# A change to a kernel

A Trainium2 kernel in raw Bass. Each change is traced through the code before it is run; then its result is given, and at the end why.

## The inputs

From the reference program:

~~~python
kernel_name = 'mk_sandwich_d2_jaxref_r8_255d4e'
~~~

The reference program's inputs, by name, type and shape:

~~~text
L0_attn_hidden_states: float32 [2, 1024, 256]
L0_attn_slope_rate: float32 [16, 1, 1]
L0_attn_w_qkv: float32 [6144, 256]
L0_attn_w_gate: float32 [2048, 256]
L0_attn_w_out: float32 [256, 2048]
L0_attn_norm_w: float32 [2048]
L0_ffn_gate_w: float32 [16, 256]
L0_ffn_w_gate_up: float32 [16, 256, 352]
L0_ffn_w_down: float32 [16, 176, 256]
L0_ffn_shared_gate_up: float32 [256, 704]
L0_ffn_shared_down: float32 [352, 256]
L1_attn_Wq: float32 [256, 256]
L1_attn_bq: float32 [256]
L1_attn_Wk: float32 [256, 32]
L1_attn_bk: float32 [32]
L1_attn_Wv: float32 [256, 32]
L1_attn_bv: float32 [32]
L1_attn_Wo: float32 [256, 256]
L1_attn_bo: float32 [256]
L1_ffn_w_gate_up: float32 [2048, 256]
L1_ffn_w_down: float32 [256, 1024]
~~~

## The kernel

This version passes the check below. Parts that the changes do not touch are left out, as marked.

~~~python
import math
import numpy as np
import concourse.bass as bass
from concourse import mybir
from concourse.alu_op_type import AluOpType as ALU
from contextlib import ExitStack
F32 = mybir.dt.float32
F32R = mybir.dt.float32r
BF16, F16 = mybir.dt.bfloat16, mybir.dt.float16
I32 = mybir.dt.int32
ACT = mybir.ActivationFunctionType
AX = mybir.AxisListType
P = 128
BATCH, SEQ, HID = 2, 1024, 256
TOK = BATCH * SEQ
TT = TOK // P
KT = HID // P
SEG = 512
# ... lines 19 to 24 left out
DMA = 16
# ... lines 26 to 34 left out
class Scope:
# ... lines 36 to 53 left out
    def sb(self, name, shape, dt=F32):
        if name in self.row_names:
            first, self.row_used = self.row_used, self.row_used + math.prod(shape[1:])
            part = self.row[:, first:self.row_used]
            if len(shape) == 4:
                part = part.rearrange("p (a b c) -> p a b c", a=shape[1], b=shape[2])
            return part
# ... lines 61 to 118 left out
class Norms:
# ... lines 120 to 233 left out
    def dve_first(self, dve, chain, arrived):
        at = slice(TPS, 2 * TPS)
        for j in range(TPS):
            dve.wait_ge(arrived[j], DMA)
# ... lines 238 to 304 left out
class AttentionOutput:
# ... lines 306 to 332 left out
        at = self.columns(g)
# ... lines 334 to 337 left out
        at = self.columns(g)
# ... lines 339 to 342 left out
        at = self.columns(g)
# ... lines 344 to 347 left out
        at = self.columns(g)
        act.wait_ge(self.spread_ready, g + 1)
        act.activation(self.root[:, at], self.spread[:, at], ACT.Sqrt).then_inc(self.root_ready, 1)
    def pe_turn(self, pe, g, banks):
        pe.wait_ge(self.spread_ready, g + 1)
        for half in range(2):
            for i in range(2):
                for f in range(KT):
                    at = slice((2 * half + i) * P, (2 * half + i + 1) * P)
                    last = pe.transpose(banks[half][:, i * HID + f * P:i * HID + (f + 1) * P], self.keep.acc[:, g, f, at], self.keep.ident[:])
            last.then_inc(self.back, 1)
    def act_take(self, act, g, banks):
        act.wait_ge(self.factor_ready, g + 1)
        for half in range(2):
            act.wait_ge(self.back, 2 * g + half + 1)
            for i in range(2):
                t = g * TPS + 2 * half + i
                last = act.activation(self.y[:, t, :], banks[half][:, i * HID:(i + 1) * HID], ACT.Copy, scale=self.factor[:, t:t + 1])
            last.then_inc(self.y_ready, 1)
def linear_attention(nc, keep, x, slope, w_pairs, wout_pairs, norm_w, output, after):
    with Scope(nc, "lin") as c:
# ... lines 369 to 373 left out
        two = lambda n, dt=F32: c.sb(n, [P, 2, SEG], dt)
# ... lines 375 to 384 left out
        q_mm, k_mm, v_mm, g_mm, t_mm, s_mm, d_mm, o_mm, w_mm = (sem(n + "_mm") for n in "qkvgtsdow")
# ... lines 386 to 400 left out
        def pe_pass(pe, hp, first, last_pass=False):
# ... lines 402 to 424 left out
            for seg in range(SEGS):
# ... lines 426 to 453 left out
                for b in range(2):
# ... lines 455 to 464 left out
                    last.then_inc(v_mm, 1)
# ... lines 466 to 526 left out
        HALVES = (slice(0, 512), slice(512, 1024))
# ... lines 528 to 543 left out
        def act_split(act, hp):
            act.wait_ge(raw_in, DMA * (hp + 1))
            for half in HALVES:
                act.activation(w_hi[:, :, half], raw[:, :, half], ACT.Copy).then_inc(w_hi_done, 1)
# ... lines 548 to 550 left out
        def act_pass(act, hp, first, last):
            for seg in range(SEGS):
# ... lines 553 to 561 left out
                for b in range(2):
                    act.wait_ge(v_mm, 2 * t + 1 + b)
# ... lines 564 to 623 left out
        def dve_split_half(dve, hp, n):
            dve.wait_ge(w_hi_done, 2 * hp + 1 + n)
            half = HALVES[n]
            dve.tensor_tensor(w_lo[:, :, half], raw[:, :, half], w_hi[:, :, half].bitcast(F32), ALU.subtract).then_inc(w_lo_done, 1)
# ... lines 628 to 630 left out
        def accumulate(dve, t, seg):
            for f in range(KT):
                dve.wait_ge(w_mm, 2 * t + 1 + f)
                part = keep.acc[:, seg, f, :]
                dve.tensor_tensor(part, part, bank[4 + f][:], ALU.add).then_inc(acc_sb, 1)
        def dve_pass(dve, hp, first, last, chain, norms_chain=None):
            for seg in range(SEGS):
# ... lines 638 to 658 left out
                if closing:
# ... lines 660 to 663 left out
                    after.dve_late_stats(dve, norms_chain, "y", seg - 1, lambda half: dve.wait_ge(output.y_ready, 2 * seg - 1 + half))
# ... lines 665 to 703 left out
        def pool_pass(pool, hp, first, last=False):
            for seg in range(SEGS):
# ... lines 706 to 712 left out
                part = keep.squares[:, seg * SEG:(seg + 1) * SEG]
                for a in range(2):
# ... lines 715 to 718 left out
                    pool.tensor_tensor(part, part, sq[:, a, :], ALU.add).then_inc(squares_sb, 1)
# ... lines 720 to 814 left out
class Affine:
# ... lines 816 to 821 left out
    def statistics(self, dve, chain, tiles, g, half):
        js = (2 * half, 2 * half + 1)
# ... lines 824 to 848 left out
class AddNorm:
# ... lines 850 to 854 left out
    def statistics(self, dve, chain, g, half):
        self.affine.statistics(dve, chain, self.y[:, g * TPS:(g + 1) * TPS, :], g, half)
# ... lines 857 to 870 left out
        a, at = self.affine, slice(2 * h, 2 * h + 2)
# ... lines 872 to 921 left out
class TurnNorm:
# ... lines 923 to 926 left out
    def statistics(self, dve, chain, g, half):
        self.affine.statistics(dve, chain, self.keep.x[:, g * TPS:(g + 1) * TPS, :], g, half)
# ... lines 929 to 1137 left out
def feed_forward(nc, keep, y, before, turn, fetched, out):
    with Scope(nc, "ffn") as c:
# ... lines 1140 to 1144 left out
        after = AddNorm(c, keep, "after", y, None, keep.last_added)
# ... lines 1146 to 1149 left out
        with nc.Block() as block:
# ... lines 1151 to 1179 left out
            def _(dve):
# ... lines 1181 to 1183 left out
                for half in range(2):
                    before.statistics(dve, chain, 1, half)
# ... lines 1186 to 1295 left out
        self.before, self.every = c.sb("before", [P, P], BF16), c.sb("every", [P, P], BF16)
# ... lines 1297 to 1320 left out
        made, upto, before = self.made, self.upto, self.before
# ... lines 1322 to 1413 left out
        left, one, weight = ((self.score, self.ones[:, 0], self.keep.weight1), (self.rest, self.ones[:, 1], self.keep.weight2))[n]
# ... lines 1415 to 1449 left out
        both = rest.rearrange("p (b t) e -> p b t e", b=1).broadcast_to([P, 2, TT, NE])
# ... lines 1451 to 1642 left out
def experts(nc, keep, expert_down, tokens_x, sorted_y):
    y, output, norms, w_up, w_down, gate_w, expert_up = keep.route
    with Scope(nc, "route") as c:
# ... lines 1646 to 1657 left out
        with nc.Block() as block:
# ... lines 1659 to 1688 left out
            def _(dve):
                chain = Chain(dve, own)
                norms.dve_late_stats(dve, chain, "x", L - 1)
                norms.dve_late_stats(dve, chain, "y", L, lambda half: dve.wait_ge(output.y_ready, 2 * L + half + 1))
# ... lines 1693 to 1788 left out
def moe_keep(keep, c):
# ... lines 1790 to 1795 left out
    keep.arrived = [c.sem(f"arrived{t}") for t in range(TT)]
    keep.xs_in = [c.sem(f"xs_in{b}") for b in range(4)]
    keep.k_moved = [c.sem(f"k_moved{b}") for b in range(BATCH)]
# ... lines 1799 to 1805 left out
WH, WD, WG, WIN = 16, 16, 2, 32
REP = WH // WG
STEP = WIN // 2
USED = SEQ // WIN * STEP + STEP
WPAIRS = SEQ // WIN // 2
GD = WG * WD
RR = REP // 4
class WindowWeights:
    def __init__(self, c):
# ... lines 1815 to 1818 left out
        self.bq, self.bkv = sb("bq", [P, RR]), sb("bkv", [2 * GD, 1])
        self.zero, self.arrived, self.split_hi, self.split_lo = (c.sem(n) for n in ("wkv_zero", "win_arrived", "win_split_hi", "win_split_lo"))
    def sp_load(self, sp, w):
        loads = [(self.wq[:], w["Wq"].rearrange("(k p) n -> p k n", p=P))]
        loads += [(self.wkv[:, :, n * GD:(n + 1) * GD], w[name].rearrange("(k p) n -> p k n", p=P)) for n, name in enumerate(("Wk", "Wv"))]
        loads += [(self.bkv[n * GD:(n + 1) * GD, :], w[name]) for n, name in enumerate(("bk", "bv"))]
# ... lines 1825 to 1828 left out
        for to, source in loads:
            sp.dma_start(to, source).then_inc(self.arrived, DMA)
    def pool_zero(self, pool):
        pool.memset(self.wkv[:], 0.0).then_inc(self.zero, 1)
    def act_high(self, act):
        act.wait_ge(self.arrived, self.loads * DMA)
# ... lines 1835 to 1842 left out
PER_BATCH = TT // BATCH
class GroupNorm:
# ... lines 1845 to 1858 left out
    def part(self, k, i):
# ... lines 1860 to 1876 left out
    def dve_apply(self, dve, k, tiles, done):
        dve.wait_ge(self.affine_ready[k], 1)
        for i in tiles:
            dve.tensor_scalar(self.part(k, i), self.source(k)[:, self.tiles[i], :], self.mean_var[k][:, i, 0:1], self.scale[k][:, i:i + 1],
                              ALU.subtract, ALU.mult).then_inc(done, 1)
    def act_apply(self, act, k, tiles):
        act.wait_ge(self.affine_ready[k], 2)
        for i in tiles:
            act.activation(self.part(k, i), self.source(k)[:, self.tiles[i], :], ACT.Identity,
# ... lines 1886 to 1918 left out
    def dve_x_by_tile(self, dve, chain):
        for i in range(self.n + 1):
            if i < self.n:
                dve.wait_ge(self.z_ready["y"], i + 1)
                xs = self.keep.x[:, self.tiles[i], :]
                dve.tensor_tensor(xs, xs, self.part("y", i), ALU.add).then_inc(self.added, 1)
# ... lines 1925 to 1936 left out
    def pe_turn(self, pe, banks):
        for j in range(TPS):
            self.pe_wait_x(pe, j)
            for k in range(KT):
                last = pe.transpose(banks[k][:, j * P:(j + 1) * P], self.part("x", j)[:, k * P:(k + 1) * P], self.keep.ident[:])
                if j == TPS - 1:
                    last.then_inc(self.turned, 1)
    def pe_turn_tail(self, pe, bank):
        self.pe_wait_x(pe, TPS)
        for k in range(KT):
            last = pe.transpose(bank[:, k * TAIL_ROWS:(k + 1) * TAIL_ROWS], self.part("x", TPS)[0:TAIL_ROWS, k * P:(k + 1) * P],
# ... lines 1948 to 1950 left out
        at, _ = self.columns()
# ... lines 1952 to 1960 left out
        at, _ = self.columns()
# ... lines 1962 to 1965 left out
        at = self.columns()[1]
# ... lines 1967 to 1969 left out
    keep.sorted_y = sorted_y
def window_attention(nc, keep, y, weights, before, turn, fetched, w):
    with Scope(nc, "tail") as c:
        sb = c.sb
        sorted_y = keep.sorted_y
        q3 = sb("q3", [P, RR, WPAIRS, 4, WIN])
        sb("rest_of_split", [P, 256])
        bank = c.banks(8)
        net = Swiglu(nc, c, keep, y, bank, SHARED, SHARED_EARLY, keep.shared)
        net.split_before = True
        oP = sb("oP", [P, BATCH, RR, WPAIRS * 2 * WIN])
        spare = sb("spare", [P, TPS, HID])[:]
        own, pool_own, taken = c.sem("own"), c.sem("pool_own"), c.sem("taken")
        turned = bank[6:8]
        turn.banks = turned
        RING, AHEAD = 8, 3
        got = keep.acc[:].rearrange("p s k t -> p (s k t)").rearrange("p (b r f) -> p b r f", b=2, r=RING)
        z = {"y": [spare, before.z[:, 0:1, :]], "x": [turn.z, before.z[:, 1:2, :]]}
        power, powered, table = sb("power", [P, USED_TILES]), c.sem("powered"), sb("table", [P, 1])
        zero, zero_made = sb("zero", [P, 1]), c.sem("zero_made")
        used = [GroupNorm(c, f"used{b}", keep, y, list(range(b * PER_BATCH, b * PER_BATCH + USED_TILES)), z, True, power, True, (2, 3) if b == 0 else ()) for b in range(BATCH)]
        rest = [GroupNorm(c, f"rest{b}", keep, y, list(range(b * PER_BATCH + USED_TILES, (b + 1) * PER_BATCH)), z, False, power) for b in range(BATCH)]
        ORDER = [t for group in used + rest for t in group.tiles]
        STEPS = [(g, j) for g in range(SHARED_EARLY, SEGS) for j in range(net.J)]
        arrived = keep.arrived
        wq_hi, wq_lo, wkv_hi, wkv_lo = weights.wq_hi, weights.wq_lo, weights.wkv_hi, weights.wkv_lo
        wo, bo, bq, bkv = weights.wo, weights.bo, weights.bq, weights.bkv
        qT = sb("qT", [P, BATCH, RR, USED])
        kvT = keep.squares[0:2 * GD, 0:BATCH * USED].rearrange("p (b t) -> p b t", b=BATCH)
        q2 = sb("q2", [P, REP, WPAIRS * WIN])
        k2 = keep.more.rearrange("p (h g n) -> p h g n", h=2, g=WG)
        VS = 2 * GD + 2 * WG
        v2 = sb("v2", [P, BATCH, WPAIRS, VS])
        vdup = oP[:, 1].rearrange("p r n -> p (r n)").rearrange("p (m h g k) -> p m h g k", m=WPAIRS, h=2, g=WG)
        less, prob = ([a[:, x, :] for x in range(2)] for a in (net.silu, net.h))
        pT, raw_o = [sb(f"pT{x}", [P, SEG])[:] for x in range(2)], [sb(f"raw_o{x}", [P, 4, VS])[:] for x in range(2)]
        most, inv = ([sb(f"{n}{x}", [P, SEG // WIN]) for x in range(2)] for n in ("most", "inv"))
        o = [sb(f"o{x}", [P, 4 * 2 * GD])[:] for x in range(2)]
        k_zero, v_zero, v_one = keep.k_zero, keep.v_zero, keep.v_one
        vdup_sb, oP_sb = (c.sem(n) for n in ("vdup", "oP"))
        q3_sb = [c.sem(f"q3_{n}") for n in range(BATCH * RR)]
        q_mm, kv_mm, v_mm, q_sb, kv_sb, v_sb = (c.sem(n) for n in ("q_mm", "kv_mm", "v_mm", "q_sb", "kv_sb", "v_sb"))
        s_mm, most_sb, less_sb, prob_sb, t_mm, pT_sb, o_mm, raw_o_sb, inv_sb, o_sb, y_mm, y_sb = (
            c.sem(n) for n in ("s_mm", "most", "less", "prob", "t_mm", "pT", "o_mm", "raw_o", "inv", "o", "y_mm", "y_done"))
        k_moved, q_moved = keep.k_moved, [c.sem(f"q_moved{n}") for n in range(BATCH * RR)]
        HALF = USED // 2
        JOBS = [(b, rr, mq) for b in range(BATCH) for mq in range(4) for rr in range(RR)]
        NJ, NB = len(JOBS), len(JOBS) // BATCH
        kv_bank, q_bank, v_bank, tail_bank = (bank[0:2], turned), (bank[2:4], turned), (bank[5], bank[7]), (bank[2], bank[5])
        rows = lambda b, half, n=1: slice(b * 2 * GD + half * GD, b * 2 * GD + (half + n) * GD)
        by_window = lambda a: a.rearrange("p (w k) -> p w k", k=WIN)
        spread_w = lambda a: a.rearrange("p (w o) -> p w o", o=1).broadcast_to([P, SEG // WIN, WIN])
        pair = lambda n: JOBS[n][0] * TT // 4 + JOBS[n][2]
        PARTS = (slice(0, 4), slice(4, WPAIRS))
        def arranged(n, part):
            b, rr = n // RR, n % RR
            return (q3[rows(b, 0, 2), rr, PARTS[part]].rearrange("p m r q -> p r m q"),
                    q2[rows(b, 0, 2), rr * 4:rr * 4 + 4, :].rearrange("p r (m q) -> p r m q", q=WIN)[:, :, PARTS[part], :])
        def move_q(eng, b, rr, rs):
            eng.wait_ge(q_sb, 2 * (b * RR + rr) + 2)
            for r in rs:
                for half in range(2):
                    eng.dma_start(q2[rows(b, half), rr * 4 + r, :],
                                  qT[r * GD:(r + 1) * GD, b, rr, half * STEP:half * STEP + WPAIRS * WIN]).then_inc(q_moved[b * RR + rr], DMA)
        def value_blocks(b):
            for half in range(2):
                for g in range(WG):
                    at = (half * WG + g) * WIN
                    col = half * GD + g * WD
                    yield (v2[at:at + WIN, b, :, col:col + WD],
                           v_bank[b][at:at + WIN, :].rearrange("p (m n) -> p m n", n=GD)[:, :, g * WD:(g + 1) * WD])
        with nc.Block() as block:
            @block.sync
            def _(sp):
                weights.sp_load(sp, w)
                sp.wait_ge(k_zero, 1)
                for b in range(BATCH):
                    sp.wait_ge(kv_sb, 2 * b + 2)
                    for half in range(2):
                        for g in range(WG):
# ... lines 2050 to 2062 stand in the diff
                chain = Chain(pool, pool_own)
                weights.pool_zero(pool)
                for norm in (before, turn):
                    pool.memset(norm.affine.power[:], -0.5).then_inc(norm.affine.powered, 1)
                pool.memset(zero[:], 0.0).then_inc(zero_made, 1)
                pool.memset(power[:], -0.5).then_inc(powered, 1)
                pool.wait_ge(powered, 1)
# ... lines 2070 to 2075 stand in the diff
                        pool.wait_ge(taken, n - RING + 1)
                    if n >= AHEAD:
                        pool.wait_ge(arrived[ORDER[n - AHEAD]], 2 * DMA)
                    for x, slot in enumerate((keep.slot1, keep.slot2)):
                        pool.indirect_dma_start(out=got[:, x, n % RING, :], out_offset=None, in_=sorted_y,
                                                in_offset=bass.IndirectOffsetOnAxis(ap=slot[:, t:t + 1], axis=0)).then_inc(arrived[t], DMA)
                    if n == 5:
                        a.pool_scale(pool, chain, "y")
                    if n == 6:
                        a.pool_scale(pool, chain, "x")
                c0.pool_scale(pool, chain, "y")
                for n in range(NJ):
                    pool.wait_ge(raw_o_sb, n + 1)
                    pool.wait_ge(inv_sb, n + 1)
                    if n >= 2:
                        pool.wait_ge(oP_sb, n - 1)
                    pool.tensor_tensor(o[n % 2].rearrange("p (j i d) -> p j i d", j=4, d=WD), raw_o[n % 2][:, :, 0:2 * GD].rearrange("p j (i d) -> p j i d", d=WD),
                                       inv[n % 2][:].rearrange("p (j i o) -> p j i o", j=4, o=1).broadcast_to([P, 4, 2 * WG, WD]), ALU.mult).then_inc(o_sb, 1)
                    if n == 3:
                        c1.pool_scale(pool, chain, "y")
                    if n == 4:
                        c0.add(pool)
                    if n == 5:
                        a.pool_shift_x(pool)
                    if n == 6:
                        b.pool_shift_x(pool)
                    if n == 8:
                        c1.add(pool)
                    if n == 7:
                        before.affine.scale_and_shift(pool, chain, 0)
                    if n == 11:
                        turn.affine.scale_and_shift(pool, chain, 0)
            @block.vector
            def _(dve):
                chain = Chain(dve, own)
                (a, b), (c0, c1) = used, rest
                def weigh(group, *places):
                    for i in places:
                        t = group.tiles[i]
                        n = ORDER.index(t)
                        if t // TPS >= SHARED_EARLY:
                            dve.wait_ge(net.y_sb, 2 * (t // TPS - SHARED_EARLY + 1))
                        dve.wait_ge(arrived[t], 2 * DMA)
                        chain.link(dve.scalar_tensor_tensor(y[:, t, :], got[:, 0, n % RING, :], keep.weight1[:, t:t + 1], y[:, t, :], ALU.mult, ALU.add))
                        dve.scalar_tensor_tensor(y[:, t, :], got[:, 1, n % RING, :], keep.weight2[:, t:t + 1], y[:, t, :], ALU.mult, ALU.add).then_inc(taken, 1)
                        dve.wait_ge(taken, n + 1)
                        group.dve_stats(dve, chain, "y", i)
                def arrange(n, part):
                    dve.wait_ge(q_moved[n], 8 * DMA)
                    to, source = arranged(n, part)
                    dve.tensor_copy(to, source).then_inc(q3_sb[n], 1)
                weigh(a, 0)
                net.dve_product(dve, *STEPS[0])
                weigh(a, 1, 2)
                net.dve_product(dve, *STEPS[1])
                net.dve_product(dve, *STEPS[2])
                weigh(a, 3, 4)
                a.dve_known(dve, chain, "y")
                net.dve_product(dve, *STEPS[3])
                a.dve_x_scaled(dve, chain)
                net.dve_product(dve, *STEPS[4])
                a.dve_apply(dve, "x", a.by_dve, a.z_dve)
                net.dve_product(dve, *STEPS[5])
                weights.dve_low(dve)
                a.dve_low(dve, turned)
                a.dve_low_tail(dve, tail_bank[0])
                dve.wait_ge(v_zero, 1)
                for i in range(2 * WG):
                    dve.memset(v2[i * WIN:(i + 1) * WIN, :, :, 2 * GD + i:2 * GD + i + 1], 1.0).then_inc(v_one, 1)
                weigh(b, 0, 1)
                weigh(b, 2, 3, 4)
                b.dve_known(dve, chain, "y")
                b.dve_x_scaled(dve, chain)
                for i in range(NJ + 7):
                    if i < NJ:
                        x = i % 2
                        scores = by_window(bank[x][:])
                        dve.wait_ge(s_mm, i + 1)
                        dve.tensor_reduce(most[x][:], scores, AX.X, ALU.max).then_inc(most_sb, 1)
                        dve.wait_ge(most_sb, i + 1)
                        if i >= 2:
                            dve.wait_ge(prob_sb, i - 1)
                        dve.tensor_tensor(by_window(less[x]), scores, spread_w(most[x][:]), ALU.subtract).then_inc(less_sb, 1)
                    if i == NJ - 1:
                        dve.wait_ge(a.shifted, a.n)
                        before.add(dve, 0)
# ... lines 2162 to 2169 stand in the diff
                    if 2 <= i < 5:
                        weigh(c0, i - 2)
                    if i == 4:
                        c0.dve_known(dve, chain, "y")
                    if 5 <= i < 8:
                        weigh(c1, i - 5)
                    if i == 7:
                        c1.dve_known(dve, chain, "y")
                    if 4 <= i < NJ + 4:
                        n = i - 4
                        dve.wait_ge(raw_o_sb, n + 1)
                        if n >= 2:
                            dve.wait_ge(o_sb, n - 1)
                        dve.reciprocal(inv[n % 2][:].rearrange("p (j i) -> p j i", j=4), raw_o[n % 2][:, :, 2 * GD:VS]).then_inc(inv_sb, 1)
                    if 5 <= i < NJ + 5:
                        n = i - 5
                        bb, rr, mq = JOBS[n]
                        dve.wait_ge(o_sb, n + 1)
                        if bb and mq == 0 and rr == 0:
                            dve.wait_ge(v_mm, BATCH)
                        dve.transpose(oP[:, bb, rr, mq * 4 * 2 * WIN:(mq + 1) * 4 * 2 * WIN], o[n % 2]).then_inc(oP_sb, 1)
                    if i == NB - 1:
                        arrange(RR, 0)
                        arrange(RR, 1)
                    if 7 <= i and JOBS[i - 7][1] == RR - 1:
                        t = pair(i - 7)
                        if t % 4 >= 2:
                            dve.wait_ge(rest[t // 4].z_ready["y"], rest[t // 4].n)
                        dve.wait_ge(y_mm, t + 1)
                        dve.tensor_tensor(y[:, 2 * t:2 * t + 2, :], bank[5][:].rearrange("p (a f) -> p a f", a=2),
                                          bo[:].rearrange("p (o f) -> p o f", o=1).broadcast_to([P, 2, HID]), ALU.add).then_inc(y_sb, 1)
                        if t < 2:
                            dve.wait_ge(y_sb, t + 1)
                            before.statistics(dve, chain, 0, t)
                    if i == NJ + 5:
                        turn.dve_low(dve, 0)
            @block.scalar
            def _(act):
                (a, b), (c0, c1) = used, rest
                def take_kv(b):
                    for n in range(2):
                        act.wait_ge(kv_mm, 2 * b + n + 1)
                        act.activation(kvT[:, b, n * HALF:(n + 1) * HALF], kv_bank[b][n][0:2 * GD, 0:HALF], ACT.Identity, bias=bkv[:, 0:1]).then_inc(kv_sb, 1)
                def take_q(b, rr):
                    for n in range(2):
                        i = (b * RR + rr) * 2 + n
                        act.wait_ge(q_mm, i + 1)
# ... lines 2217 to 2224 stand in the diff
                            last = act.activation(vdup[GD:2 * GD, :, half, g, :], v, ACT.Copy)
                    last.then_inc(vdup_sb, 1)
                def values(b):
                    act.wait_ge(v_one, 2 * WG)
                    act.wait_ge(v_mm, b + 1)
                    for to, source in value_blocks(b):
                        last = act.activation(to, source, ACT.Copy)
                    last.then_inc(v_sb, 1)
                def arrange(n, part):
                    act.wait_ge(q_moved[n], 8 * DMA)
                    to, source = arranged(n, part)
                    act.activation(to, source, ACT.Copy).then_inc(q3_sb[n], 1)
                net.act_step(act, *STEPS[0])
                net.act_step(act, *STEPS[1])
                weights.act_high(act)
                net.act_step(act, *STEPS[2])
                act.wait_ge(zero_made, 1)
                act.activation(k2, zero[:, 0:1].rearrange("p (h g n) -> p h g n", h=1, g=1).broadcast_to([P, 2, WG, WPAIRS * WIN]), ACT.Copy).then_inc(k_zero, 1)
                net.act_step(act, *STEPS[3])
                flat_v = v2[:].rearrange("p b m n -> p (b m n)")
                act.activation(flat_v, zero[:, 0:1].broadcast_to([P, BATCH * WPAIRS * VS]), ACT.Copy).then_inc(v_zero, 1)
                net.act_step(act, *STEPS[4])
                net.act_output(act, SHARED_EARLY)
                net.act_step(act, *STEPS[5])
                a.act_apply(act, "x", (0, 1, 4))
                a.act_high(act, turned)
                a.act_high_tail(act, tail_bank[0])
                net.act_output(act, SEGS - 1)
                take_kv(0)
# ... lines 2254 to 2265 stand in the diff
                        b.act_apply(act, "x", range(b.n))
                    if i == 2:
                        b.act_high(act, turned)
                        b.act_high_tail(act, tail_bank[1])
                    if i == 4:
                        take_kv(1)
                    if i in (5, 6):
                        take_q(1, i - 5)
                    if i == 5:
                        duplicate(1)
                    if i == 7:
                        values(1)
                    if i < NJ:
                        act.wait_ge(less_sb, i + 1)
# ... lines 2280 to 2287 stand in the diff
                        if n >= 2:
                            act.wait_ge(o_mm, n - 1)
                        act.activation(pT[n % 2], bank[2 + n % 2][:], ACT.Copy).then_inc(pT_sb, 1)
                    if 3 <= i < NJ + 3:
                        n = i - 3
                        act.wait_ge(o_mm, n + 1)
                        if n >= 2:
                            act.wait_ge(inv_sb, n - 1)
                            act.wait_ge(o_sb, n - 1)
                        act.activation(raw_o[n % 2].rearrange("p j v -> p (j v)"), bank[4][:, 0:4 * VS], ACT.Copy).then_inc(raw_o_sb, 1)
                    if i == 6:
                        c0.act_apply(act, "y", range(c0.n))
                    if i == 10:
                        act.wait_ge(c0.added, c0.adds())
                        c1.act_apply(act, "y", range(c1.n))
                    if i == NB - 1:
                        arrange(RR + 1, 0)
                        arrange(RR + 1, 1)
                    if i == NB + 5:
                        before.act_apply(act, 0)
                    if i == NJ - 1:
                        act.activation(table[:], power[:, 0:1], ACT.Silu)
                    if i == NJ + 1:
                        turn.act_apply(act, 0)
                turn.act_high(act, 0)
            @block.tensor
            def _(pe):
                def project(to, w_hi, w_lo, cols, b, n):
                    toks = slice(b * SEQ + n * HALF, b * SEQ + (n + 1) * HALF)
                    for f in range(KT):
                        last = three_passes(nc, to[:, 0:HALF], (w_hi[:, f, cols], w_lo[:, f, cols]),
                                            (keep.xT_hi[:, f, toks], keep.xT_lo[:, f, toks]), f == 0, f == KT - 1)
                    return last
                def project_kv(b):
                    pe.wait_ge(used[b].high if b == 0 else used[b].low, KT + 1)
                    pe.wait_ge(weights.split_lo, 2)
                    for n in range(2):
                        toks = slice(b * SEQ + n * HALF, b * SEQ + (n + 1) * HALF)
                        to = kv_bank[b][n][:, 0:HALF]
                        for f in range(KT):
                            nc.tensor.matmul(to, wkv_hi[:, f, 0:P], keep.xT_hi[:, f, toks], start=f == 0, stop=False)
                            nc.tensor.matmul(to, wkv_lo[:, f, 0:P], keep.xT_hi[:, f, toks], start=False, stop=False)
                        if b == n == 0:
                            pe.wait_ge(used[b].low, KT + 1)
                        for f in range(KT):
                            last = nc.tensor.matmul(to, wkv_hi[:, f, 0:P], keep.xT_lo[:, f, toks], start=False, stop=f == KT - 1)
                        last.then_inc(kv_mm, 1)
                def project_q(b, rr):
                    for n in range(2):
                        i = (b * RR + rr) * 2 + n
                        if rr:
                            pe.wait_ge(q_sb, i - 1)
                        elif b:
# ... lines 2341 to 2347 stand in the diff
                        last = pe.transpose(v_bank[b][:, m * GD:(m + 1) * GD], vdup[GD:2 * GD, m, :, :, :].rearrange("p h g k -> p (h g k)"),
                                            keep.ident[GD:2 * GD, GD:2 * GD])
                    last.then_inc(v_mm, 1)
                for n, step in enumerate(STEPS):
                    net.pe_up(pe, *step)
                    if n >= 2:
                        net.pe_down(pe, *STEPS[n - 2])
                net.pe_down(pe, *STEPS[-2])
                used[0].pe_turn(pe, turned)
                pe.wait_ge(net.product_sb, len(STEPS) - 1)
                used[0].pe_turn_tail(pe, tail_bank[0])
                net.pe_down(pe, *STEPS[-1])
                project_kv(0)
                for rr in range(RR):
                    project_q(0, rr)
                pe.wait_ge(net.y_sb, 2 * (SEGS - SHARED_EARLY))
                turn_v(0)
                for i in range(NJ + 7):
                    if i < NJ:
                        b, rr, mq = JOBS[i]
                        if i % NB == 0:
                            pe.wait_ge(k_moved[b], 4 * DMA)
                        if mq < 2:
                            pe.wait_ge(q3_sb[b * RR + rr], mq + 1)
                        if i < 2:
                            pe.wait_ge(kv_sb, 2)
                        else:
                            pe.wait_ge(less_sb, i - 1)
                        for j in range(4):
                            at = slice((mq * 4 + j) * WIN, (mq * 4 + j + 1) * WIN)
                            last = pe.matmul(bank[i % 2][:, j * P:(j + 1) * P].rearrange("p (a k) -> p a k", k=WIN), q3[rows(b, 0, 2), rr, mq * 4 + j].rearrange("p r q -> p (r q)"),
                                             k2[rows(b, 0, 2), :, :, at].rearrange("p a g k -> p (a g) k"), start=True, stop=True)
                        last.then_inc(s_mm, 1)
                    if 2 <= i < NJ + 2:
                        n = i - 2
                        pe.wait_ge(prob_sb, n + 1)
                        if n == 0:
                            pe.wait_ge(q_sb, 2 * RR)
                        if n >= 2:
                            pe.wait_ge(pT_sb, n - 1)
                        for j in range(4):
                            last = pe.transpose(bank[2 + n % 2][:, j * P:(j + 1) * P], prob[n % 2][:, j * P:(j + 1) * P], keep.ident[:])
                        last.then_inc(t_mm, 1)
                    if 3 <= i < NJ + 3:
                        n = i - 3
                        b, rr, mq = JOBS[n]
                        pe.wait_ge(pT_sb, n + 1)
                        pe.wait_ge(v_sb, b + 1)
                        if n >= 1:
                            pe.wait_ge(raw_o_sb, n)
                        for j in range(4):
# ... lines 2399 to 2405 stand in the diff
                        used[1].pe_turn_tail(pe, tail_bank[1])
                    if i == 3:
                        project_kv(1)
                    if i in (4, 5):
                        project_q(1, i - 4)
                    if i == 6:
                        turn_v(1)
                    if i == NJ + 5:
                        turn.pe_turn(pe, 0)
                    if 6 <= i < NJ + 6 and JOBS[i - 6][1] == RR - 1:
                        n = i - 6
                        b, t = JOBS[n][0], pair(n)
                        pe.wait_ge(oP_sb, n + 1)
                        if t == 0:
                            pe.wait_ge(used[1].low, KT + 1)
                        else:
                            pe.wait_ge(y_sb, t)
                        for a in range(2):
                            tile = JOBS[n][2] * 2 + a
                            for rr in range(RR):
                                last = pe.matmul(bank[5][:, a * HID:(a + 1) * HID], oP[:, b, rr, tile * P:(tile + 1) * P], wo[:, rr, :],
                                                 start=rr == 0, stop=rr == RR - 1)
                        last.then_inc(y_mm, 1)
def lay_out_window(Wq, bq, Wk, bk, Wv, bv, Wo, bo):
    return {"Wq": Wq, "bq": np.ascontiguousarray(bq.reshape(RR, P).T), "Wk": Wk, "bk": bk.reshape(GD, 1),
            "Wv": Wv, "bv": bv.reshape(GD, 1), "Wo": Wo, "bo": bo}
def build_program(nc, a, out, tokens_x, sorted_y):
    keep = Keep()
    with Scope(nc, "keep") as whole:
        allocate(nc, keep, whole)
        moe_keep(keep, whole)
        y = whole.sb("y", [P, TT, HID])
        with Scope(nc, "linear_out") as c:
            keep.acc, keep.squares = c.sb("acc", [P, SEGS, KT, SEG]), c.sb("squares", [P, TOK])
            output = AttentionOutput(c, keep, y)
            normed = keep.acc[:].rearrange("p s k t -> p (s k t)").rearrange("p (t f) -> p t f", f=HID)
            after = Norms(c, keep, "after", y, None, normed)
            linear_attention(nc, keep, a["x"], a["slope"], a["wp"], a["wop"], a["nw"], output, after)
            with Scope(nc, "window") as c_window:
                window = WindowWeights(c_window)
                with Scope(nc, "shared") as c_shared:
                    keep.shared = SwigluWeights(c_shared, SHARED)
                    with Scope(nc, "experts_up") as c_up:
                        keep.expert_up, keep.expert_up_in = c_up.sb("expert_up", [P, NE, KT, 2 * INNER]), c_up.sem("expert_up_in")
                        close_attention_and_route(nc, keep, y, output, after, a["shared_gate_up"], a["shared_down"], a["gw"], tokens_x, a["wgu"])
                        experts(nc, keep, a["wdn"], tokens_x, sorted_y)
                    combine_and_norm(nc, keep, sorted_y, y, window, a)
                before, turn = AddNorm(c_window, keep, "before", y), TurnNorm(c_window, keep, "turn", c_window.sb("turn_z", [P, TPS, HID])[:])
                fetched = Fetched(c_window, FFN, keep.acc[:].rearrange("p s k t -> p (s k t)"), keep.squares[:])
                window_attention(nc, keep, y, window, before, turn, fetched, a)
                feed_forward(nc, keep, y, before, turn, fetched, out.rearrange("b (t p) f -> p (b t) f", p=P))
def kernel(L0_attn_hidden_states, L0_attn_slope_rate, L0_attn_w_qkv, L0_attn_w_gate, L0_attn_w_out, L0_attn_norm_w,
           L0_ffn_gate_w, L0_ffn_w_gate_up, L0_ffn_w_down, L0_ffn_shared_gate_up, L0_ffn_shared_down,
           L1_attn_Wq, L1_attn_bq, L1_attn_Wk, L1_attn_bk, L1_attn_Wv, L1_attn_bv, L1_attn_Wo, L1_attn_bo,
           L1_ffn_w_gate_up, L1_ffn_w_down):
    import concourse.bacc as bacc
    from concourse.bass_utils import run_bass_kernel_spmd
    arrays = {
        "x": L0_attn_hidden_states, "slope": L0_attn_slope_rate,
        **lay_out_linear(L0_attn_w_qkv, L0_attn_w_gate, L0_attn_w_out, L0_attn_norm_w),
        **lay_out_moe(L0_ffn_gate_w, L0_ffn_w_gate_up, L0_ffn_w_down),
        "shared_gate_up": L0_ffn_shared_gate_up, "shared_down": L0_ffn_shared_down,
        **lay_out_window(L1_attn_Wq, L1_attn_bq, L1_attn_Wk, L1_attn_bk, L1_attn_Wv, L1_attn_bv, L1_attn_Wo, L1_attn_bo),
        "ffn_up": L1_ffn_w_gate_up.T, "ffn_down": L1_ffn_w_down.T,
    }
    arrays = {f"in_{n}": np.ascontiguousarray(v) for n, v in arrays.items()}
    nc = bacc.Bacc("TRN2", target_bir_lowering=False, num_devices=1)
    a = {n[3:]: nc.dram_tensor(n, v.shape, mybir.dt.from_np(v.dtype), kind="ExternalInput").ap() for n, v in arrays.items()}
    out = nc.dram_tensor("out", (BATCH, SEQ, HID), F32, kind="ExternalOutput").ap()
    tokens_x = nc.dram_tensor("tokens_x", (TOK, HID), F32).ap()
    sorted_y = nc.dram_tensor("sorted_y", (SLOTS, HID), F32).ap()
    build_program(nc, a, out, tokens_x, sorted_y)
    return run_bass_kernel_spmd(nc, [arrays], core_ids=[0]).results[0]["out"]
~~~

## The check

Each version is built for the chip and then run in the instruction-level simulator with its race detector on. The run must end, and the outputs must be finite and agree with the reference within bounds. A version can fail by a data race, a semaphore race, a deadlock, NaN or inf, wrong values, a read of memory that it has not written, or a refusal by the build. The simulator fills memory that was never written with NaN and refuses most reads of bytes that still belong to an earlier tile.

## Change 1, to the kernel above

~~~diff
--- before.py
+++ after.py
@@ -2050,13 +2050,13 @@
                             at = b * 2 * GD + half * GD + g * WD
                             sp.dma_start(k2[at:at + WD, half, g, :], kvT[g * WD:(g + 1) * WD, b, half * STEP:half * STEP + WPAIRS * WIN]).then_inc(k_moved[b], DMA)
                     for rr in range(RR):
-                        move_q(sp, b, rr, (0, 1) if b == rr == 0 else range(4))
+                        move_q(sp, b, rr, range(4) if b else (0, 1))
                 sp.wait_ge(taken, TT)
                 for n in range(BATCH * RR):
                     sp.wait_ge(q_moved[n], 8 * DMA)
                 for b in range(BATCH):
                     sp.wait_ge(k_moved[b], 4 * DMA)
-                sp.wait_ge(vdup_sb, BATCH)
+                sp.wait_ge(vdup_sb, 2 * WG + 1)
                 fetched.load(sp, w["ffn_up"], w["ffn_down"])
             @block.gpsimd
             def _(pool):
@@ -2070,6 +2070,14 @@
                 (a, b), (c0, c1) = used, rest
                 for n, t in enumerate(ORDER):
                     if n == BATCH * USED_TILES:
+                        for t_ahead in ORDER[n - AHEAD:n]:
+                            pool.wait_ge(arrived[t_ahead], 2 * DMA)
+                        pool.wait_ge(kv_sb, 2)
+                        for half in range(2):
+                            v = kvT[GD:2 * GD, 0, half * STEP:half * STEP + WPAIRS * WIN].rearrange("p (m k) -> p m k", k=WIN)
+                            for g in range(WG):
+                                pool.tensor_copy(vdup[GD:2 * GD, :, half, g, :], v).then_inc(vdup_sb, 1)
+                        pool.wait_ge(vdup_sb, 2 * WG)
                         b.pool_scale(pool, chain, "y")
                         b.pool_scale(pool, chain, "x")
                     if n >= RING:
@@ -2162,8 +2170,6 @@
                         dve.wait_ge(before.added, 1)
                         for half in range(2):
                             turn.statistics(dve, chain, 0, half)
-                    if i == 0:
-                        arrange(0, 1)
                     if i == 2:
                         b.dve_low(dve, turned)
                         b.dve_low_tail(dve, tail_bank[1])
@@ -2217,8 +2223,7 @@
                         act.activation(qT[:, b, rr, n * HALF:(n + 1) * HALF], q_bank[b][n][:, 0:HALF], ACT.Identity, bias=bq[:, rr:rr + 1]).then_inc(q_sb, 1)
                 def duplicate(b):
                     act.wait_ge(kv_sb, 2 * b + 2)
-                    if b:
-                        act.wait_ge(v_mm, b)
+                    act.wait_ge(v_mm, b)
                     for half in range(2):
                         v = kvT[GD:2 * GD, b, half * STEP:half * STEP + WPAIRS * WIN].rearrange("p (m k) -> p m k", k=WIN)
                         for g in range(WG):
@@ -2254,12 +2259,14 @@
                 take_q(0, 0)
                 move_q(act, 0, 0, (2, 3))
                 take_q(0, 1)
-                duplicate(0)
-                arrange(0, 0)
+                move_q(act, 0, 1, (2, 3))
                 act.wait_ge(powered, 1)
                 act.activation(table[:], power[:, 0:1], ACT.Exp)
+                arrange(0, 0)
                 values(0)
-                arrange(1, 0)
+                for part in range(2):
+                    arrange(1, part)
+                arrange(0, 1)
                 for i in range(NJ + 4):
                     if i == 1:
                         act.wait_ge(a.turned, KT + 1)
@@ -2280,8 +2287,6 @@
                         if i >= 2:
                             act.wait_ge(t_mm, i - 1)
                         act.activation(prob[i % 2], less[i % 2], ACT.Exp, scale=float(WD) ** -0.5).then_inc(prob_sb, 1)
-                    if i == 2:
-                        arrange(1, 1)
                     if 2 <= i < NJ + 2:
                         n = i - 2
                         act.wait_ge(t_mm, n + 1)
@@ -2341,7 +2346,7 @@
                             pe.wait_ge(kv_sb, 2 * b + n + 1)
                         project(q_bank[b][n], wq_hi, wq_lo, slice(rr * P, (rr + 1) * P), b, n).then_inc(q_mm, 1)
                 def turn_v(b):
-                    pe.wait_ge(vdup_sb, b + 1)
+                    pe.wait_ge(vdup_sb, 2 * WG + b)
                     if b:
                         pe.wait_ge(q_sb, 2 * BATCH * RR)
                     for m in range(WPAIRS):
@@ -2399,7 +2404,7 @@
                             last = pe.matmul(bank[4][:, j * VS:(j + 1) * VS], pT[n % 2][:, j * P:(j + 1) * P], v2[:, b, mq * 4 + j, :],
                                              start=True, stop=True)
                         last.then_inc(o_mm, 1)
-                    if i == 1:
+                    if i == 2:
                         pe.wait_ge(used[0].low, KT + 1)
                         used[1].pe_turn(pe, turned)
                         pe.wait_ge(v_sb, 1)
~~~

### Trace

1. The hunks, in order.
 - SP: `move_q` for batch 0 now takes r = 0,1 for both rr, and batch 1 takes all four. The final wait on `vdup_sb` goes from 2 to 2*WG+1 = 5.
 - Pool: at n = BATCH*USED_TILES, new waits on `arrived` and `kv_sb`, four `tensor_copy` from kvT (in `keep.squares`) to vdup (in oP[:, 1]), and a wait for 4.
 - DVE: `arrange(0, 1)` removed at i = 0.
 - ACT: `duplicate` waits on `v_mm` without the `if b`.
 - ACT prologue: `duplicate(0)` goes, `move_q(act, 0, 1, (2, 3))` comes, and all four batch-0 arranges are issued there. `arrange(1, 1)` leaves i = 2.
 - PE: `turn_v` waits `2 * WG + b`. The turn of `used[1]` moves from i = 1 to i = 2 (banks 6, 7, 5).

2. q move counts. Each `move_q` issues len(rs)*2 DMAs.
 - q_moved[0] gets SP 4 + ACT 4 = 8. q_moved[1] gets SP 4 + ACT 4 = 8. q_moved[2] and q_moved[3] get 8 each from SP.
 - Every wait is `8 * DMA`, the full total. The Trainium skill's DMA page says only the full count means landed data, and no partial count is used here.
 - The ACT call waits for q_sb >= 2*1+2 = 4, after `take_q(0, 1)` has issued increments 3 and 4 on ACT. ACT r = 2,3 and SP r = 0,1 write disjoint q2 rows. Each r is issued once.

3. Pool copy operands. USED = 32*16+16 = 528 and HALF = 264.
 - The source is kvT partitions 32:64, columns 0..511 or 16..527, shape [32, 16, 32]. The target `vdup[GD:2 * GD, :, half, g, :]` is [32, 16, 32].
 - Both are F32 SBUF, so no PSUM reaches GpSimd. vdup holds 16*2*2*32 = 2048 elements, equal to RR*16*64 = 2048 of oP[:, 1].
 - `pool.wait_ge(kv_sb, 2)` covers both ACT writes, columns 0..263 and 264..527. All bytes read are written.

4. Do Pool names get overwritten? The new loops bind `t_ahead`, `half`, `v` and `g`. The gather still uses `t`, and `b.pool_scale` still uses the GroupNorm `b`. No shadowing.

5. vdup_sb by hand. Pool adds 1 to 4, each on its own copy. PE `turn_v(0)` needs 4, so all four copies are done. It yields v_mm = 1.
 - ACT `duplicate(1)` waits kv_sb >= 4 and v_mm >= 1, rewrites vdup and adds the fifth. `turn_v(1)` needs 5, and SP needs 5.
 - Could ACT's increment stand in for one of Pool's? It lies causally after PE's wait for 4, so no. Pool's own wait for 4 is likewise met only by Pool's copies. The overwrite follows PE's transposes through v_mm.
 - DVE's transposes into oP[:, 1] wait `v_mm, BATCH`, as before.

6. Does Pool block at n = 10? USED_TILES covers 528 tokens, so 5, and the branch is n = 10.
 - The `arrived` waits name ORDER[7:10]. Gathers 8 and 9 needed taken >= 1 and 2, which `weigh(a, ...)` on DVE supplies, so those gathers are already issued and finish alone.
 - kv_sb >= 2 needs `take_kv(0)`, which needs PE `project_kv(0)`, which needs the high and low of `used[0]` and the weights.
 - The Pool part of that, `a.pool_scale` for y and x, is issued at n = 5 and 6. `pool_zero` is at the start.
 - The printed DVE stream reaches `a.dve_low` and its tail before any `weigh(b, ...)`. Nothing printed before kv_sb = 2 needs a gather from n >= 10 or `b.pool_scale`.
 - The wait therefore closes without a cycle. The helper bodies are left out; their positions are as printed.

7. ACT prologue. `arrange(0, 0)` waits q_moved[0], then `values(0)` waits v_one >= 4 and v_mm >= 1.
 - v_one comes from DVE memsets before `weigh(b, 0, 1)`, behind v_zero, which ACT issued earlier. v_mm comes from PE `turn_v(0)`, behind vdup_sb = 4 and net.y_sb.
 - `net.act_output(act, SEGS - 1)` precedes `take_kv(0)` on ACT. PE does not need q3_sb before `turn_v(0)`.
 - Then come `arrange(1, 0)`, `arrange(1, 1)` and `arrange(0, 1)`, each behind q_moved at full count. SP issues its share behind k_zero, kv_sb and q_sb, all already raised by ACT. No cycle.

8. q3_sb as PE reads it. JOBS open (0,0,0), (0,1,0), (0,0,1), (0,1,1).
 - Job 0 needs q3_sb[0] >= 1, job 1 needs q3_sb[1] >= 1, job 2 needs q3_sb[0] >= 2, job 3 needs q3_sb[1] >= 2.
 - Semaphores 0 and 1 are now raised by ACT alone, part 0 before part 1; the Trainium skill's PSUM page calls the ScalarE queue strict FIFO. The count therefore identifies the part.
 - Batch 1 still has both parts of one semaphore on one engine: DVE for q3_sb[2], ACT for q3_sb[3].

9. What did DVE lose with `arrange(0, 1)`? Only `wait_ge(q_moved[0], 8 * DMA)`. Its later work writes less, xT_lo, y, most, inv, oP, q3 and keep.x among others, none of which those DMAs touch (they read qT and write q2). PE gets its ordering from ACT. For `duplicate(0)`, ACT loses a wait on its own kv_sb; `take_kv(1)` writes kvT[:, 1], not Pool's source.

10. PE turn at i = 2. Its scores need less_sb >= 1 (DVE i = 0) and its transpose for n = 0 needs prob_sb >= 1 (ACT i = 0). The turn then needs b's x, applied by ACT at i = 1.
 - ACT at i = 2 blocks in `b.act_high` until the turn. Does PE need ACT's i = 2 exp first? The value needed is prob_sb 1, not 3, so no.
 - DVE at i = 2 needs s_mm >= 3 and prob_sb >= 1, raised before the turn. Then `b.dve_low` waits for it.
 - PE i = 3 `project_kv(1)` follows DVE's low. The pT use at i = 3 is served by ACT i = 2 after high.

11. Banks with the new order. The transpose for n = 0 into bank 2 now runs before the turn. The bank's old readers are closed by `pe.wait_ge(q_sb, 2 * RR)`, and the first tail by the low wait inside `project_kv(0)`. Turn banks 6 and 7 sit behind `used[0].low`; bank 5 sits behind `v_sb, 1`, after `values(0)` read it.

12. End of block. SP loads over `keep.acc` and `keep.squares` after taken, q_moved, k_moved and vdup_sb = 5. The fifth increment lies behind all four Pool reads of kvT, so those reads are covered.

13. Forecast. The riskiest new access is Pool's read of kvT and write of vdup. `pool.wait_ge(kv_sb, 2)` closes its start, and `pe.wait_ge(vdup_sb, 2 * WG + b)` with the SP wait for 5 closes its end. The turn at i = 2 shows no cycle. A pass is expected, the left-out helpers being the remaining doubt.

Verdict before the run: it passes the check (chance of passing: 88 in 100).

### Result

The version passed the check. It also gave the right result on a Trainium2 chip.

## Why change 1 passed

A near version failed with a data race:

~~~text
RaceCondition: Serialization hazard (Pool instruction with Q7 core 2 reading SBUF partitions 32-47 then Pool instruction with Q7 core 0 reading SBUF partitions 32-47): the earlier instruction completes at semaphore $111 >= 32 and engine Pool has only waited for $111 >= 0 when the current instruction issues; two Q7 cores both reading, or both writing, the same 16 SBUF partitions at the same time can corrupt data and hang the Pool engine (seen on trn2 hardware). Make the Pool engine wait for the earlier instruction's completion before it issues the current one.
Earlier instruction:
[cut]
~~~

From that version to this one:

~~~diff
--- before.py
+++ after.py
@@ -2071,4 +2071,6 @@
                 for n, t in enumerate(ORDER):
                     if n == BATCH * USED_TILES:
+                        for t_ahead in ORDER[n - AHEAD:n]:
+                            pool.wait_ge(arrived[t_ahead], 2 * DMA)
                         pool.wait_ge(kv_sb, 2)
                         for half in range(2):
@@ -2076,4 +2078,5 @@
                             for g in range(WG):
                                 pool.tensor_copy(vdup[GD:2 * GD, :, half, g, :], v).then_inc(vdup_sb, 1)
+                        pool.wait_ge(vdup_sb, 2 * WG)
                         b.pool_scale(pool, chain, "y")
                         b.pool_scale(pool, chain, "x")
~~~

The fragile place is Pool's four `tensor_copy` calls set among the gathers. The rule comes from the message: two Q7 cores must not both read, or both write, the same 16 partitions at once, so Pool must wait for the earlier instruction's completion. The GPSIMD page adds that consecutive Pool instructions are no barrier between cores.

The copies start at `GD` = 32, so core 0 takes partitions 32-47. A gather reads `slot[:, t:t + 1]` from partition 0, where core 2 takes 32-47.

Of the `arrived` semaphores, gather n waits only for `arrived[ORDER[n - AHEAD]]`; its wait on `taken` reaches only tiles long since consumed. The last before the copies, n = 9, waits for `ORDER[6]`, so 7, 8 and 9 may be open. The loop over `ORDER[n - AHEAD:n]` waits for exactly those three at `2 * DMA` = 32.

The near version lacked both that loop and the wait on `vdup_sb`. Its message names core 2 then core 0 on 32-47, with the earlier instruction complete at 32 and waited for only to 0. That fits the second gather of a tile, which completes at `2 * DMA`, followed by a copy; only the loop orders that pair. The ids are cut, so which of the three tiles it was is not shown.

`pool.wait_ge(vdup_sb, 2 * WG)` guards the other side, from the copies to `b.pool_scale` and gather 10. Removing that line alone was not run. The four copies share one start partition, so each core keeps its own rows.

The trace in hindsight. The forecast was right, but the deciding hazard was never examined. Step 3 checked shapes and the PSUM rule for the copies, not their start partition. Steps 5 and 6 treated the new Pool waits only as counts and possible deadlocks.

Step 13 is false: "`pool.wait_ge(kv_sb, 2)` closes its start". The near version had that line and raced; the `arrived` waits for `ORDER[7:10]` are also needed, and `pool.wait_ge(vdup_sb, 2 * WG)` guards the end.

The other counts recompute: 8 moves per `q_moved`, `vdup_sb` 4 then 5, the branch at n = 10, 2048 elements. Steps 6, 9, 10 and 11 leaned partly on helpers left out. The pass settles their ordering doubts for the simulator; the separate chip run shows the right result there.

To carry over. A wait on the data's producer need not supply it: here `kv_sb` does not, for the gathers still open.
